# A change to a kernel

A Trainium2 kernel in Tile. Each change is traced through the code before it is run; then its result is given, and at the end why.

## The inputs

The reference program's inputs, by name, type and shape:

~~~text
x: float32 [4, 1024, 1024]
fside_BxSxS_0: float32 [4, 1024, 1024]
cond_512: float32 [4, 256]
L0_cond_w: float32 [1024]
L0_cond_u: float32 [1024]
L0_ffn_weight: float32 [1024, 1024]
L0_ffn_bias: float32 [1024]
~~~

## The kernel

This version passes the check below.

~~~python
from contextlib import ExitStack
import math
import concourse.bass as bass
import concourse.tile as tile
from concourse import mybir
from concourse.masks import make_identity
from concourse._compat import with_exitstack
F32 = mybir.dt.float32
F32R = mybir.dt.float32r
AF = mybir.ActivationFunctionType
ALU = mybir.AluOpType
AX = mybir.AxisListType
E30 = math.exp(30.0)
G_MIN = 2.0**-40
F32_MAX = 3.4028234663852886e38
@with_exitstack
def kernel_body(
    ctx: ExitStack,
    tc: tile.TileContext,
    x: bass.AP,
    kv: bass.AP,
    time_emb: bass.AP,
    w: bass.AP,
    u: bass.AP,
    weight: bass.AP,
    bias: bass.AP,
    out: bass.AP,
):
    nc = tc.nc
    P = 128
    B, T, C = x.shape
    TD = time_emb.shape[1]
    NT = T // P
    NC = C // P
    H = 512
    NH = T // H
    PER = H // P
    const = ctx.enter_context(tc.tile_pool(name="const", bufs=1))
    gpool = ctx.enter_context(tc.tile_pool(name="gpool", bufs=3 * NC))
    rows = ctx.enter_context(tc.tile_pool(name="rows", bufs=2))
    gate_rows = ctx.enter_context(tc.tile_pool(name="gate_rows", bufs=3))
    resid = ctx.enter_context(tc.tile_pool(name="resid", bufs=2))
    work = ctx.enter_context(tc.tile_pool(name="work", bufs=2))
    eu_pool = ctx.enter_context(tc.tile_pool(name="eu_pool", bufs=3))
    own = ctx.enter_context(tc.tile_pool(name="own", bufs=2))
    den_pool = ctx.enter_context(tc.tile_pool(name="den_pool", bufs=3))
    num_pool = ctx.enter_context(tc.tile_pool(name="num_pool", bufs=3))
    ps_c = ctx.enter_context(tc.tile_pool(name="ps_c", bufs=1, space=bass.MemoryType.PSUM))
    ps_k = ctx.enter_context(tc.tile_pool(name="ps_k", bufs=1, space=bass.MemoryType.PSUM))
    ps_g = ctx.enter_context(tc.tile_pool(name="ps_g", bufs=1, space=bass.MemoryType.PSUM))
    ps_o = ctx.enter_context(tc.tile_pool(name="ps_o", bufs=2, space=bass.MemoryType.PSUM))
    ps_t = ctx.enter_context(tc.tile_pool(name="ps_t", bufs=1, space=bass.MemoryType.PSUM))
    k_rows = {}
    sg_rows = {}
    x_res = {}
    x_pairs = {}
    k_ps = {}
    sg_ps = {}
    dens = {}
    nums = {}
    eus = {}
    euks = {}
    gated = {}
    inits = {}
    prods = {}
    z_sb = {}
    turned = {}
    w_rows = {}
    def log_exp_tables():
        nc.scalar.preload_act_table_set("natural_log_exp_and_others")
    def column_block(t, g):
        b, cc = divmod(g, NC)
        return t[b, :, cc * P : (cc + 1) * P].rearrange("(n p) c -> p n c", p=P)
    def load_k(g):
        t = rows.tile([P, NT, P], F32, tag="k_rows", name=f"k_rows_{g}")
        nc.sync.dma_start(out=t, in_=column_block(kv, g))
        k_rows[g] = t
    def load_gate(g):
        t = gate_rows.tile([P, NT, P], F32, tag="sg_rows", name=f"sg_rows_{g}")
        nc.sync.dma_start(out=t, in_=column_block(x, g))
        sg_rows[g] = t
    def act_gate(g):
        nc.scalar.activation(sg_rows[g], sg_rows[g], AF.Sigmoid)
    def group(q):
        b, r = divmod(q, NH * NC)
        h, oc = divmod(r, NC)
        return b, h, oc
    def pair_of(t, q):
        b, h, oc = group(q)
        return t[b, h * H : (h + 1) * H, oc * P : (oc + 2) * P].rearrange(
            "(n p) c -> p n c", p=P
        )
    def hold(q, t):
        x_pairs[q] = t
        x_res[q], x_res[q + 1] = t[:, :, :P], t[:, :, P:]
    def stage(q):
        t = resid.tile([P, PER, 2 * P], F32, tag="x_res", name=f"staged_{q}")
        hold(q, t)
    def store(q):
        nc.sync.dma_start(out=pair_of(out, q), in_=x_pairs[q])
    def add_x(b, n):
        rows = slice(n * P, (n + 1) * P)
        nc.gpsimd.dma_start(
            out=out[b, rows, :], in_=x[b, rows, :], accum_op=ALU.add, max_dma_last_dim=8192
        )
    def column(tag, *shape):
        return const.tile([P, *shape], F32, tag=tag, name=tag)
    ident = column("ident", P)
    make_identity(nc, ident)
    setup = own.tile([P, T], F32, tag="euk", name="setup")
    wub_rows = setup[: 3 * NC, :P]
    ones = setup[:B, P : 2 * P]
    emb = setup[:B, 2 * P : 2 * P + TD]
    tf_col = const.tile([B, 1], F32, tag="tf_col", name="tf_col")
    tf_diag = const.tile([B, B], F32, tag="tf_diag", name="tf_diag")
    wub = column("wub", 3, NC)
    bias_col = wub[:, 2, :]
    half = column("half", B)
    neg_s = column("neg_s", B)
    ew = column("ew", NC)
    dec0 = column("dec0", NC)
    decay = column("decay", B, NC)
    gain = column("gain", B, NC)
    inv_g = column("inv_g", B, NC)
    ln_g = column("ln_g", B, NC)
    u_g = column("u_g", B, NC)
    top = column("top", B, NC)
    floor = column("floor", B, NC)
    bank = ps_c.tile([P, H], F32, tag="bank", name="bank")
    decay_ps = bank[:, : B * NC].rearrange("p (b n) -> p b n", n=NC)
    edge = column("edge", B, NC)
    def scalars_of_batches():
        nc.vector.memset(ones, 1.0)
        nc.vector.tensor_reduce(tf_col, emb, AX.X, ALU.add)
        nc.scalar.activation(tf_col, tf_col, AF.Exp, scale=-1.0)
        nc.vector.tensor_scalar(tf_col, tf_col, 1.0, F32_MAX, ALU.add, ALU.min)
        nc.vector.reciprocal(tf_col, tf_col)
        nc.vector.tensor_scalar(tf_diag, ident[:B, :B], tf_col, None, ALU.mult)
        tf = ps_t.tile([P, B], F32, tag="turned", name="tf")
        nc.tensor.matmul(tf, ones, tf_diag, start=True, stop=True)
        return tf
    def scalars_of_channels():
        wub_ps = ps_g.tile([P, T], F32, tag="sgT", name="wub_ps")
        nc.tensor.transpose(wub_ps[:, : 3 * NC], wub_rows, ident[: 3 * NC, : 3 * NC])
        nc.vector.tensor_copy(wub, wub_ps[:, : 3 * NC].rearrange("p (i n) -> p i n", n=NC))
        nc.scalar.activation(ew, wub[:, 0, :], AF.Exp)
        nc.scalar.activation(dec0, ew, AF.Exp, scale=-1.0)
    def over_batches(t):
        return t.unsqueeze(1).to_broadcast([P, B, NC])
    def scalars_of_both(tf):
        nc.vector.tensor_scalar(half, tf, 0.5, 0.5, ALU.mult, ALU.add)
        nc.vector.tensor_mul(
            decay, over_batches(dec0), half.unsqueeze(2).to_broadcast([P, B, NC])
        )
        nc.vector.tensor_copy(decay_ps, decay)
        nc.gpsimd.tensor_scalar(gain, decay, -1.0, 1.0, ALU.mult, ALU.add)
        nc.gpsimd.tensor_scalar(edge, decay, 1.0, None, ALU.add)
        nc.gpsimd.tensor_mul(gain, gain, edge)
        nc.gpsimd.tensor_scalar(gain, gain, G_MIN, None, ALU.max)
        nc.scalar.activation(ln_g, gain, AF.Ln)
        nc.gpsimd.tensor_sub(u_g, over_batches(wub[:, 1, :]), ln_g)
    def scalars_of_own_terms():
        nc.vector.reciprocal(inv_g, gain)
        nc.gpsimd.tensor_scalar(top, inv_g, E30, None, ALU.mult)
        nc.gpsimd.tensor_mul(edge, decay, inv_g)
        nc.gpsimd.tensor_scalar(floor, inv_g, 1e-8, None, ALU.mult)
    def scalars_needed_late(tf):
        nc.vector.tensor_scalar(neg_s, tf, -0.2, -0.8, ALU.mult, ALU.add)
        nc.gpsimd.tensor_scalar(neg_s, neg_s, 1.0 / C, None, ALU.mult)
    wT = const.tile([P, NC, C], F32R, tag="wT", name="wT")
    alpha = const.tile([P, NC], F32, tag="alpha", name="alpha")
    out_scale = column("out_scale", B, NC)
    shift = const.tile([P, 1], F32, tag="shift", name="shift")
    def load_weight(oc):
        wr = resid.tile([P, C], F32, tag="x_res", name=f"w_rows_{oc}")
        nc.sync.dma_start(out=wr, in_=weight[oc * P : (oc + 1) * P, :])
        w_rows[oc] = wr
    def prepare_weight(oc):
        wr = w_rows[oc]
        for h in range(NC // PER):
            tr = ps_o.tile([P, PER, P], F32, tag="po", name=f"wtr_{oc}_{h}")
            for j in range(PER):
                ic = h * PER + j
                nc.tensor.transpose(tr[:, j, :], wr[:, ic * P : (ic + 1) * P], ident)
            nc.scalar.activation(
                wT[:, h * PER : (h + 1) * PER, oc * P : (oc + 1) * P],
                tr,
                AF.Sign,
                scale=2.0**100,
                bias=shift,
            )
        nc.scalar.activation(wr, wr, AF.Abs, accum_out=alpha[:, oc : oc + 1])
    def out_scales():
        for b in range(B):
            nc.scalar.activation(
                out_scale[:, b, :], alpha, AF.Copy, scale=neg_s[:, b : b + 1]
            )
    def pe_transpose_k(g):
        kT = ps_k.tile([P, T], F32, tag="kT", name=f"kT_{g}")
        for s in range(NT):
            nc.tensor.transpose(kT[:, s * P : (s + 1) * P], k_rows[g][:, s, :], ident)
        k_ps[g] = kT
    def pe_transpose_gate(g):
        t = ps_g.tile([P, T], F32, tag="sgT", name=f"sgT_{g}")
        for s in range(NT):
            nc.tensor.transpose(t[:, s * P : (s + 1) * P], sg_rows[g][:, s, :], ident)
        sg_ps[g] = t
    def act_exponentials(g):
        b, cc = divmod(g, NC)
        den = den_pool.tile([P, T], F32, tag="den", name=f"den_{g}")
        nc.scalar.activation(den, k_ps[g], AF.Exp)
        dens[g] = den
    def act_own_exponentials(g):
        b, cc = divmod(g, NC)
        eu = eu_pool.tile([P, T], F32, tag="eu", name=f"eu_{g}")
        nc.scalar.activation(eu, k_ps[g], AF.Exp, bias=u_g[:, b, cc : cc + 1])
        eus[g] = eu
    halves = [slice(h * H, (h + 1) * H) for h in range(NH)]
    first_rows = []
    first_ps = []
    def load_first_k():
        for h in range(NH):
            t = rows.tile([P, NT, P], F32, tag="k_rows", name="k_rows_0") if h == 0 else (
                eu_pool.tile([P, NT, P], F32, tag="eu", name="k_rows_0b")
            )
            blocks = slice(h * PER, (h + 1) * PER)
            nc.sync.dma_start(out=t[:, blocks, :], in_=column_block(kv, 0)[:, blocks, :])
            first_rows.append(t)
    def pe_transpose_first_k():
        for h, (pool, tag) in enumerate(((ps_k, "kT"), (ps_g, "sgT"))):
            t = pool.tile([P, T], F32, tag=tag, name=f"kT_0_{h}")
            for i in range(h * PER, (h + 1) * PER):
                nc.tensor.transpose(
                    t[:, i * P : (i + 1) * P], first_rows[h][:, i, :], ident
                )
            first_ps.append(t)
    def act_first_exponentials():
        dens[0] = den_pool.tile([P, T], F32, tag="den", name="den_0")
        for h, ts in enumerate(halves):
            nc.scalar.activation(dens[0][:, ts], first_ps[h][:, ts], AF.Exp)
    def first_numerator(h):
        ts = halves[h]
        if h == 0:
            nums[0] = num_pool.tile([P, T], F32, tag="num", name="num_0")
        num = nums[0]
        nc.vector.scalar_tensor_tensor(
            num[:, ts], dens[0][:, ts], E30, first_ps[h][:, ts], ALU.min, ALU.mult
        )
        nc.vector.tensor_tensor_scan(
            num[:, ts],
            decay_ps[:, 0, :1].to_broadcast([P, H]),
            num[:, ts],
            num[:, H - 1 : H] if h else 0.0,
            ALU.mult,
            ALU.add,
        )
    def first_own_terms():
        eu = eu_pool.tile([P, T], F32, tag="eu", name="eu_0")
        euk = own.tile([P, T], F32, tag="euk", name="euk_0")
        eus[0], euks[0] = eu, euk
        for h, ts in enumerate(halves):
            nc.scalar.activation(
                eu[:, ts], first_ps[h][:, ts], AF.Exp, bias=u_g[:, 0, :1]
            )
            nc.vector.scalar_tensor_tensor(
                euk[:, ts], eu[:, ts], top[:, 0, :1], first_ps[h][:, ts],
                ALU.min, ALU.mult,
            )
    def pool_clamp(g):
        nc.gpsimd.tensor_scalar(dens[g], dens[g], E30, 0.0, ALU.min, ALU.max)
    def dve_numerator_terms(g):
        num = num_pool.tile([P, T], F32, tag="num", name=f"num_{g}")
        nc.vector.scalar_tensor_tensor(num, dens[g], E30, k_ps[g], ALU.min, ALU.mult)
        nums[g] = num
    def dve_own_terms(g):
        b, cc = divmod(g, NC)
        euk = own.tile([P, T], F32, tag="euk", name=f"euk_{g}")
        nc.vector.scalar_tensor_tensor(
            euk, eus[g], top[:, b, cc : cc + 1], k_ps[g], ALU.min, ALU.mult
        )
        euks[g] = euk
    def decay_row(g):
        b, cc = divmod(g, NC)
        return decay_ps[:, b, cc : cc + 1].to_broadcast([P, T])
    def forward(g, t):
        nc.vector.tensor_tensor_scan(t, decay_row(g), t, 0.0, ALU.mult, ALU.add)
    def act_edge(g, t, which):
        b, cc = divmod(g, NC)
        init = work.tile([P, 1], F32, tag=which, name=f"{which}_{g}")
        nc.scalar.activation(
            init, t[:, T - 1 :], AF.Copy, scale=edge[:, b, cc : cc + 1]
        )
        inits[g, which] = init
    def backward(g, t, which):
        back = t[:, ::-1]
        nc.vector.tensor_tensor_scan(
            back, decay_row(g), back, inits[g, which], ALU.mult, ALU.add
        )
    def dma_own_numerator(g):
        nc.gpsimd.dma_start(out=nums[g], in_=euks[g], accum_op=ALU.add)
    def dve_denominator(g, ts=slice(0, T)):
        b, cc = divmod(g, NC)
        nc.vector.scalar_tensor_tensor(
            dens[g][:, ts], eus[g][:, ts], top[:, b, cc : cc + 1], dens[g][:, ts],
            ALU.min, ALU.add,
        )
    def floor_den(g, ts=slice(0, T), engine=nc.gpsimd):
        b, cc = divmod(g, NC)
        engine.tensor_scalar(
            dens[g][:, ts], dens[g][:, ts], F32_MAX, floor[:, b, cc : cc + 1],
            ALU.min, ALU.max,
        )
    def act_log(g, ts=slice(0, T)):
        b, cc = divmod(g, NC)
        nc.scalar.activation(
            eus[g][:, ts], dens[g][:, ts], AF.Ln, scale=gain[:, b, cc : cc + 1]
        )
    def act_reciprocal(g, ts=slice(0, T)):
        b, cc = divmod(g, NC)
        rec = eus[g][:, ts]
        nc.scalar.activation(
            rec, rec, AF.Exp, scale=-1.0, bias=ln_g[:, b, cc : cc + 1]
        )
    def den_product(g, ts=slice(0, T), engine=nc.gpsimd):
        engine.tensor_mul(dens[g][:, ts], dens[g][:, ts], eus[g][:, ts])
    def num_product(g, ts=slice(0, T), engine=nc.gpsimd):
        engine.tensor_mul(nums[g][:, ts], nums[g][:, ts], eus[g][:, ts])
    def dve_newton_gate(g, ts=slice(0, T)):
        den = dens[g][:, ts]
        nc.vector.scalar_tensor_tensor(
            den, den, -2.0, sg_ps[g][:, ts], ALU.add, ALU.mult
        )
    def gated_product(g, ts=slice(0, T), engine=nc.gpsimd):
        engine.tensor_mul(nums[g][:, ts], dens[g][:, ts], nums[g][:, ts])
    def act_hi(g, h):
        t = gpool.tile([P, 2, H], F32R, tag="gated", name=f"gated_{g}_{h}")
        nc.scalar.copy(t[:, 0, :], nums[g][:, h * H : (h + 1) * H])
        gated[divmod(g, NC) + (h,)] = t
    def lo_part(g, h, engine=nc.gpsimd):
        t = gated[divmod(g, NC) + (h,)]
        engine.tensor_sub(
            t[:, 1, :], nums[g][:, h * H : (h + 1) * H], t[:, 0, :].bitcast(F32)
        )
    def pe_product(q, blocks):
        b, h, oc = group(q)
        if q not in prods:
            prods[q] = ps_o.tile([P, H], F32, tag="po", name=f"po_{q}")
        for cc in blocks:
            for i in range(2):
                nc.tensor.matmul(
                    prods[q],
                    wT[:, cc, oc * P : (oc + 1) * P],
                    gated[b, cc, h][:, i, :],
                    start=(cc == 0 and i == 0),
                    stop=(cc == NC - 1 and i == 1),
                )
    def act_scale(q):
        b, h, oc = group(q)
        one = slice(oc, oc + 1)
        z = work.tile([P, H], F32, tag="z", name=f"z_{q}")
        nc.scalar.activation(
            z, prods[q], AF.Identity, scale=out_scale[:, b, one], bias=bias_col[:, one]
        )
        z_sb[q] = z
    def pe_turn(q):
        t = ps_t.tile([P, PER, P], F32, tag="turned", name=f"turned_{q}")
        for s in range(PER):
            nc.tensor.transpose(t[:, s, :], z_sb[q][:, s * P : (s + 1) * P], ident)
        turned[q] = t
    wide = {}
    x_rows = {}
    last = B - 1
    def load_x_rows(n, pool, tag):
        t = pool.tile([P, C], F32, tag=tag, name=f"x_rows_{n}")
        nc.sync.dma_start(out=t, in_=x[last, n * P : (n + 1) * P, :])
        x_rows[n] = t
    def pe_spread(column_of, bank, part):
        for j in range(PER):
            oc = part * PER + j
            nc.tensor.matmul(
                bank[:, j * P : (j + 1) * P],
                column_of(oc).to_broadcast([P, P]),
                ident,
                start=True,
                stop=True,
            )
    def pe_wide_product(n, part, blocks):
        h, s = divmod(n, PER)
        for cc in blocks:
            for i in range(2):
                nc.tensor.matmul(
                    wide[n, part],
                    gated[last, cc, h][:, i, s * P : (s + 1) * P],
                    wT[:, cc, part * H : (part + 1) * H],
                    start=(cc == 0 and i == 0),
                    stop=(cc == NC - 1 and i == 1),
                )
    def dve_add_bias(n):
        nc.vector.tensor_add(x_rows[n], x_rows[n], bias_rows)
    def columns(part):
        return slice(part * H, (part + 1) * H)
    def leave_wide(n, part):
        t = work.tile([P, H], F32, tag="z", name=f"wide_{n}_{part}")
        nc.vector.tensor_mul(t, wide[n, part], alpha_rows[:, columns(part)])
        xs = x_rows[n][:, columns(part)]
        nc.vector.tensor_add(xs, xs, t)
    def store_wide(n, part):
        rows = out[last, n * P : (n + 1) * P, columns(part)]
        nc.sync.dma_start(out=rows, in_=x_rows[n][:, columns(part)])
    def finish_wide(n):
        dve_add_bias(n)
        nc.sync.dma_start(out=out[last, n * P : (n + 1) * P, :], in_=x_rows[n])
    def act_leave(q):
        if q % 2 == 0:
            stage(q)
        nc.scalar.copy(x_res[q], turned[q])
        if q % 2 == 1:
            store(q - 1)
    steps = B * NC
    lag = NC + 1
    front, back = range(NC // 2), range(NC // 2, NC)
    parts = {g: [[] for _ in range(5)] for g in range(steps)}
    for g in range(lag, steps - NC + 1):
        q = 2 * (g - lag)
        parts[g][:4] = [(q, front)], [(q, back)], [(q + 1, front)], [(q + 1, back)]
    q = 2 * NH * NC
    pieces = [(i, part) for i in range(q, q + NH * NC) for part in (front, back)]
    for i, piece in enumerate(pieces):
        g, part = divmod(i + 4, 5)
        parts[steps - NC + g][part] = [piece]
    g = steps - NC + 1
    parts[g][0] = [(q, range(NC // 2, NC - 1))]
    parts[g][1].insert(0, (q, range(NC - 1, NC)))
    adds = {g: [] for g in range(steps + 1)}
    for b in range(B - 1):
        for n in range(NT):
            adds[min((b + 1) * NC + NC - 1 + n, steps)].append((b, n))
    with tc.manual_schedule():
        nc.sync.dma_start(out=emb, in_=time_emb)
        load_first_k()
        for i, v in enumerate((w, u, bias)):
            nc.scalar.dma_start(
                out=wub_rows[i * NC : (i + 1) * NC, :],
                in_=v.rearrange("(n c) -> n c", c=P),
            )
        load_k(1)
        load_gate(0)
        load_gate(1)
        nc.vector.memset(shift, 2.0**-60)
        log_exp_tables()
        tf = scalars_of_batches()
        scalars_of_channels()
        pe_transpose_first_k()
        act_first_exponentials()
        scalars_of_both(tf)
        first_numerator(0)
        scalars_of_own_terms()
        first_numerator(1)
        first_own_terms()
        scalars_needed_late(tf)
        fresh, ready, scaled, leaving = [], [], [], []
        def product(pieces):
            for q, blocks in pieces:
                pe_product(q, blocks)
                if blocks[-1] == NC - 1:
                    fresh.append(q)
        def done():
            while fresh:
                ready.append(fresh.pop(0))
        def scale():
            while ready:
                scaled.append(ready.pop(0))
                act_scale(scaled[-1])
        def turn():
            if scaled:
                leaving.append(scaled.pop(0))
                pe_turn(leaving[-1])
        def leave():
            if leaving:
                act_leave(leaving.pop(0))
        for g in range(steps):
            b, cc = divmod(g, NC)
            final = g == steps - 1
            if g + 2 < steps:
                load_k(g + 2)
                load_gate(g + 2)
            if g < NC:
                load_weight(g)
            if final:
                for n in range(2):
                    load_x_rows(n, rows, "k_rows")
                for n in range(2, 4):
                    load_x_rows(n, gate_rows, "sg_rows")
            if g > 0:
                dve_denominator(g - 1)
                dma_own_numerator(g - 1)
            for i in adds[g]:
                add_x(*i)
            scale()
            done()
            if g > 1:
                act_hi(g - 2, 0)
                act_hi(g - 2, 1)
            product(parts[g][0])
            turn()
            if g > 0:
                floor_den(g - 1)
                act_log(g - 1)
            pool_clamp(g)
            if g > 1:
                lo_part(g - 2, 0)
                lo_part(g - 2, 1)
            if g > 0:
                forward(g, nums[g])
            act_edge(g, nums[g], "edge_num")
            if g > 0:
                act_reciprocal(g - 1)
                den_product(g - 1)
            if g > 0:
                dve_own_terms(g)
            scale()
            done()
            leave()
            if 1 <= g <= NC:
                prepare_weight(g - 1)
            if g == NC:
                out_scales()
            if not final:
                pe_transpose_k(g + 1)
                act_exponentials(g + 1)
                act_own_exponentials(g + 1)
            scale()
            product(parts[g][1])
            turn()
            if final:
                alpha_rows = den_pool.tile([P, C], F32, tag="den", name="alpha_rows")
                for part in range(2):
                    spread = ps_o.tile([P, H], F32, tag="po", name=f"spread_{part}")
                    pe_spread(
                        lambda oc: out_scale[:, last, oc : oc + 1], spread, part
                    )
                    nc.scalar.copy(alpha_rows[:, part * H : (part + 1) * H], spread)
                early = ps_k.tile([P, 2, H], F32, tag="kT", name="early_k")
                for part in range(2):
                    wide[0, part] = early[:, part, :]
                pe_wide_product(0, 0, range(NC - 2))
            backward(g, nums[g], "edge_num")
            if final:
                dma_own_numerator(g)
            if g > 0:
                num_product(g - 1)
            forward(g, dens[g])
            act_edge(g, dens[g], "edge_den")
            leave()
            done()
            scale()
            product(parts[g][2])
            if g > 0:
                dve_newton_gate(g - 1)
            if g > 0 and not final:
                gated_product(g - 1)
            gates = (g + 1, g + 2) if cc % 2 == 1 and not final else ()
            if g == 0:
                gates = (0, 1)
            for i in gates:
                act_gate(i)
            if gates:
                log_exp_tables()
            pe_transpose_gate(g)
            product(parts[g][3])
            turn()
            if parts[g][4]:
                done()
            product(parts[g][4])
            if final:
                pe_wide_product(0, 1, range(NC - 2))
            leave()
            backward(g, dens[g], "edge_den")
            if not final:
                dve_numerator_terms(g + 1)
        g = steps - 1
        bias_rows = own.tile([P, C], F32, tag="euk", name="bias_rows")
        nc.sync.dma_start(out=bias_rows, in_=bias.unsqueeze(0).to_broadcast([P, C]))
        load_x_rows(4, gate_rows, "sg_rows")
        for i in adds[steps]:
            add_x(*i)
        for part in range(2):
            wide[1, part] = ps_o.tile([P, H], F32, tag="po", name=f"early_o_{part}")
            pe_wide_product(1, part, range(NC - 2))
        wide[2, 0] = ps_t.tile([P, H], F32, tag="turned", name="early_t")
        pe_wide_product(2, 0, range(NC - 2))
        wide[2, 1] = bank
        pe_wide_product(2, 1, range(NC - 2))
        for ts in halves:
            dve_denominator(g, ts)
        for ts in halves:
            floor_den(g, ts, nc.vector)
            act_log(g, ts)
        for ts in halves:
            act_reciprocal(g, ts)
        gated_product(g - 1, engine=nc.vector)
        for h in range(NH):
            act_hi(g - 1, h)
        for h, ts in enumerate(halves):
            den_product(g, ts, nc.vector)
            num_product(g, ts, nc.vector)
            dve_newton_gate(g, ts)
            gated_product(g, ts, nc.vector)
            act_hi(g, h)
            lo_part(g - 1, h, nc.vector)
            lo_part(g, h, nc.vector)
        for n in range(5, NT):
            load_x_rows(n, eu_pool, "eu")
        waiting = [(n, part) for n in range(3) for part in range(2)]
        for cc in (NC - 2, NC - 1):
            for i in waiting:
                pe_wide_product(*i, [cc])
        for i in waiting:
            leave_wide(*i)
        early = ps_g.tile([P, 2, H], F32, tag="sgT", name="early_g")
        for part in range(2):
            wide[3, part] = early[:, part, :]
            pe_wide_product(3, part, range(NC))
        for n in range(3):
            finish_wide(n)
        for part in range(2):
            leave_wide(3, part)
        finish_wide(3)
        for n in range(4, NT):
            dve_add_bias(n)
            for part in range(2):
                wide[n, part] = ps_o.tile([P, H], F32, tag="po", name=f"po_{n}_{part}")
                pe_wide_product(n, part, range(NC))
                leave_wide(n, part)
                store_wide(n, part)
_INS = [
    'x', 'fside_BxSxS_0', 'cond_512', 'L0_cond_w', 'L0_cond_u', 'L0_ffn_weight', 'L0_ffn_bias'
]
_OUTS = [((4, 1024, 1024), 'float32')]
def kernel(**inputs):
    import numpy as _np
    import concourse.bacc as _bacc
    import concourse.tile as _tile
    from concourse import mybir as _mybir
    from concourse.bass_utils import run_bass_kernel_spmd as _run
    nc = _bacc.Bacc("TRN2", target_bir_lowering=False, num_devices=1)
    arrays, args = {}, []
    for name in _INS:
        a = _np.ascontiguousarray(inputs[name])
        arrays[f"in_{name}_dram"] = a
        args.append(nc.dram_tensor(f"in_{name}_dram", a.shape, _mybir.dt.from_np(a.dtype), kind="ExternalInput").ap())
    for i, (shape, dtype) in enumerate(_OUTS):
        dt = _mybir.dt.from_np(_np.dtype(dtype))
        args.append(nc.dram_tensor(f"out_{i}_dram", shape, dt, kind="ExternalOutput").ap())
    with _tile.TileContext(nc) as tc:
        kernel_body(tc, *args)
    r = _run(nc, [arrays], core_ids=[0])
    got = tuple(r.results[0][f"out_{i}_dram"] for i in range(len(_OUTS)))
    return got[0]
~~~

## The check

Each version is built for the chip and then run in the instruction-level simulator with its race detector on. The run must end, and the outputs must be finite and agree with the reference within bounds. A version can fail by a data race, a semaphore race, a deadlock, NaN or inf, wrong values, a read of memory that it has not written, or a refusal by the build. The simulator fills memory that was never written with NaN and refuses most reads of bytes that still belong to an earlier tile. Tile gives a tile its slot at its first write; tiles of one tag take their slots in the order in which the code first writes them, while other ready work may be reordered; a deadlock over slots is found when the kernel is built.

## Change 1, to the kernel above

~~~diff
--- before.py
+++ after.py
@@ -99,7 +99,7 @@
     def store(q):
         nc.sync.dma_start(out=pair_of(out, q), in_=x_pairs[q])
     def add_x(b, n):
-        rows = slice(n * P, (n + 1) * P)
+        rows = slice(2 * n * P, 2 * (n + 1) * P)
         nc.gpsimd.dma_start(
             out=out[b, rows, :], in_=x[b, rows, :], accum_op=ALU.add, max_dma_last_dim=8192
         )
@@ -374,36 +374,53 @@
         t = pool.tile([P, C], F32, tag=tag, name=f"x_rows_{n}")
         nc.sync.dma_start(out=t, in_=x[last, n * P : (n + 1) * P, :])
         x_rows[n] = t
-    def pe_spread(column_of, bank, part):
-        for j in range(PER):
-            oc = part * PER + j
-            nc.tensor.matmul(
-                bank[:, j * P : (j + 1) * P],
-                column_of(oc).to_broadcast([P, P]),
-                ident,
-                start=True,
-                stop=True,
-            )
-    def pe_wide_product(n, part, blocks):
+    alpha_dram = nc.dram_tensor("alpha_of_last", (C,), F32, kind="Internal").ap()
+    def store_alpha():
+        nc.sync.dma_start(
+            out=alpha_dram.rearrange("(n p) -> p n", p=P), in_=out_scale[:, last, :]
+        )
+    def load_along_rows(pool, tag, name, values):
+        t = pool.tile([P, C], F32, tag=tag, name=name)
+        nc.sync.dma_start(out=t, in_=values.unsqueeze(0).to_broadcast([P, C]))
+        return t
+    def open_wide(n, part):
+        if n == 2:
+            wide[2, 0] = ps_t.tile([P, H], F32, tag="turned", name="wide_t")
+            wide[2, 1] = bank
+        elif n in (0, 3):
+            pool, tag = (ps_k, "kT") if n == 0 else (ps_g, "sgT")
+            t = pool.tile([P, 2, H], F32, tag=tag, name=f"wide_{n}")
+            wide[n, 0], wide[n, 1] = t[:, 0, :], t[:, 1, :]
+        else:
+            t = ps_o.tile([P, H], F32, tag="po", name=f"wide_{n}_{part}")
+            wide[n, part] = t
+    def pe_wide_columns(t, n, cols, blocks):
         h, s = divmod(n, PER)
         for cc in blocks:
             for i in range(2):
                 nc.tensor.matmul(
-                    wide[n, part],
+                    t,
                     gated[last, cc, h][:, i, s * P : (s + 1) * P],
-                    wT[:, cc, part * H : (part + 1) * H],
+                    wT[:, cc, cols],
                     start=(cc == 0 and i == 0),
                     stop=(cc == NC - 1 and i == 1),
                 )
+    def pe_wide_product(n, part, blocks):
+        if (n, part) not in wide:
+            open_wide(n, part)
+        pe_wide_columns(wide[n, part], n, columns(part), blocks)
     def dve_add_bias(n):
         nc.vector.tensor_add(x_rows[n], x_rows[n], bias_rows)
     def columns(part):
         return slice(part * H, (part + 1) * H)
+    def leave_columns(ps, n, cols):
+        width = cols.stop - cols.start
+        t = work.tile([P, width], F32, tag="z", name=f"wide_{n}_{cols.start}")
+        nc.vector.tensor_mul(t, ps, alpha_rows[:, cols])
+        xs = x_rows[n][:, cols]
+        nc.vector.tensor_add(xs, xs, t)
     def leave_wide(n, part):
-        t = work.tile([P, H], F32, tag="z", name=f"wide_{n}_{part}")
-        nc.vector.tensor_mul(t, wide[n, part], alpha_rows[:, columns(part)])
-        xs = x_rows[n][:, columns(part)]
-        nc.vector.tensor_add(xs, xs, t)
+        leave_columns(wide[n, part], n, columns(part))
     def store_wide(n, part):
         rows = out[last, n * P : (n + 1) * P, columns(part)]
         nc.sync.dma_start(out=rows, in_=x_rows[n][:, columns(part)])
@@ -433,8 +450,8 @@
     parts[g][1].insert(0, (q, range(NC - 1, NC)))
     adds = {g: [] for g in range(steps + 1)}
     for b in range(B - 1):
-        for n in range(NT):
-            adds[min((b + 1) * NC + NC - 1 + n, steps)].append((b, n))
+        for n in range(NT // 2):
+            adds[min((b + 2) * NC + 2 * n, steps)].append((b, n))
     with tc.manual_schedule():
         nc.sync.dma_start(out=emb, in_=time_emb)
         load_first_k()
@@ -486,7 +503,9 @@
                 load_gate(g + 2)
             if g < NC:
                 load_weight(g)
+                store_alpha()
             if final:
+                alpha_rows = load_along_rows(den_pool, "den", "alpha_rows", alpha_dram)
                 for n in range(2):
                     load_x_rows(n, rows, "k_rows")
                 for n in range(2, 4):
@@ -502,6 +521,8 @@
                 act_hi(g - 2, 0)
                 act_hi(g - 2, 1)
             product(parts[g][0])
+            if final:
+                pe_wide_product(1, 0, range(NC - 3))
             turn()
             if g > 0:
                 floor_den(g - 1)
@@ -531,19 +552,12 @@
                 act_own_exponentials(g + 1)
             scale()
             product(parts[g][1])
+            if final:
+                pe_wide_product(1, 0, range(NC - 3, NC - 2))
+                pe_wide_product(0, 0, range(NC - 2))
             turn()
             if final:
-                alpha_rows = den_pool.tile([P, C], F32, tag="den", name="alpha_rows")
-                for part in range(2):
-                    spread = ps_o.tile([P, H], F32, tag="po", name=f"spread_{part}")
-                    pe_spread(
-                        lambda oc: out_scale[:, last, oc : oc + 1], spread, part
-                    )
-                    nc.scalar.copy(alpha_rows[:, part * H : (part + 1) * H], spread)
-                early = ps_k.tile([P, 2, H], F32, tag="kT", name="early_k")
-                for part in range(2):
-                    wide[0, part] = early[:, part, :]
-                pe_wide_product(0, 0, range(NC - 2))
+                pe_wide_product(1, 1, range(NC - 2))
             backward(g, nums[g], "edge_num")
             if final:
                 dma_own_numerator(g)
@@ -579,18 +593,12 @@
             if not final:
                 dve_numerator_terms(g + 1)
         g = steps - 1
-        bias_rows = own.tile([P, C], F32, tag="euk", name="bias_rows")
-        nc.sync.dma_start(out=bias_rows, in_=bias.unsqueeze(0).to_broadcast([P, C]))
+        bias_rows = load_along_rows(own, "euk", "bias_rows", bias)
         load_x_rows(4, gate_rows, "sg_rows")
         for i in adds[steps]:
             add_x(*i)
         for part in range(2):
-            wide[1, part] = ps_o.tile([P, H], F32, tag="po", name=f"early_o_{part}")
-            pe_wide_product(1, part, range(NC - 2))
-        wide[2, 0] = ps_t.tile([P, H], F32, tag="turned", name="early_t")
-        pe_wide_product(2, 0, range(NC - 2))
-        wide[2, 1] = bank
-        pe_wide_product(2, 1, range(NC - 2))
+            pe_wide_product(2, part, range(NC - 2))
         for ts in halves:
             dve_denominator(g, ts)
         for ts in halves:
@@ -617,9 +625,7 @@
                 pe_wide_product(*i, [cc])
         for i in waiting:
             leave_wide(*i)
-        early = ps_g.tile([P, 2, H], F32, tag="sgT", name="early_g")
         for part in range(2):
-            wide[3, part] = early[:, part, :]
             pe_wide_product(3, part, range(NC))
         for n in range(3):
             finish_wide(n)
@@ -628,11 +634,24 @@
         finish_wide(3)
         for n in range(4, NT):
             dve_add_bias(n)
+            if n == NT - 1:
+                continue
             for part in range(2):
-                wide[n, part] = ps_o.tile([P, H], F32, tag="po", name=f"po_{n}_{part}")
                 pe_wide_product(n, part, range(NC))
                 leave_wide(n, part)
                 store_wide(n, part)
+        n = NT - 1
+        for cols, pool, tag in (
+            (slice(0, H), ps_o, "po"),
+            (slice(H, 3 * H // 2), ps_o, "po"),
+            (slice(3 * H // 2, C), ps_k, "kT"),
+        ):
+            bank_of = pool.tile([P, cols.stop - cols.start], F32, tag=tag, name=f"last_{cols.start}")
+            pe_wide_columns(bank_of, n, cols, range(NC))
+            leave_columns(bank_of, n, cols)
+            nc.sync.dma_start(
+                out=out[last, n * P : (n + 1) * P, cols], in_=x_rows[n][:, cols]
+            )
 _INS = [
     'x', 'fside_BxSxS_0', 'cond_512', 'L0_cond_w', 'L0_cond_u', 'L0_ffn_weight', 'L0_ffn_bias'
 ]
~~~

### Trace

1. Hunks in order.
   - `add_x`: the row slice grows from 128 to 256 rows, with DRAM `out` and `x`.
   - `pe_spread` goes. New are `alpha_dram` (DRAM, 1024 F32), `store_alpha`, `load_along_rows`, `open_wide`, `pe_wide_columns` and a new `pe_wide_product`.
   - `leave_wide` now goes through `leave_columns`, tag "z".
   - `adds`: four entries per batch, at new steps.
   - In the loop: `store_alpha()` is added after `load_weight(g)`; at the final step `alpha_rows` is loaded by DMA into tag "den".
   - `pe_wide_product(1, 0, ...)` and `(1, 1, ...)` move into the final step, tag "po"; the spread block and its ScalarE copies go.
   - Tail: `bias_rows` through the helper; the openings of `wide` move to `open_wide`; the last row block is split into 512, 256 and 256 columns over tags "po", "po", "kT".

2. Constants: B=4, T=1024, C=1024, so NT=8, NC=8, H=512, NH=2, PER=4, steps=32, lag=9, last=3.

3. `add_x`: rows are `2*n*P` to `2*(n+1)*P`, with n in 0..3. That gives 0–255, 256–511, 512–767 and 768–1023, so each row is covered once. The steps are `min((b+2)*8 + 2n, 32)`: b=0 at 16, 18, 20, 22; b=1 at 24, 26, 28, 30; b=2 all at 32.
   Are the stores of those rows issued earlier in program order? For b=0, groups q=0..7 (h=0) are multiplied at steps 9 to 12 and stored by about step 13; n=0 and n=1 follow at 16 and 18. Groups q=8..15 are multiplied at 13 to 16 and leave by about 17; n=2 comes at 20. For b=2, q=47 is multiplied at step 31 part 0 (pieces index 31, 31+4=35, divmod by 5 gives 7 and 0). It leaves inside step 31, before the adds of step 32. The accumulate is issued from GpSimd, as the Trainium skill's DMA page requires, and Tile orders it against the stores to the same bytes. This closes.

4. `open_wide` and the "po" slots (2). At step 31, `product(parts[31][0])` finishes q=47. Does the next "po" tile, `wide_1_0`, find a slot? It takes that of q=46. Group 46 finishes at step 30 part 3; `if parts[g][4]: done()` at step 30 makes it ready, and the first `scale()` of step 31 issues `act_scale(46)`. That is before the first matmul into `wide_1_0`, so there is no cycle.
   `wide_1_1` then needs the slot of q=47. After part 0, `done()` following `dve_own_terms` makes 47 ready, and the `scale()` before `product(parts[g][1])` scales it. `pe_wide_product(1, 1, ...)` is issued after that. Parts 1 to 4 of step 31 are empty, so no other "po" tile comes between. This closes.

5. Are the gated operands there for the early products? The call after part 0 uses cc 0..4 (g up to 28), and the next uses cc 5 (g=29). `act_hi(29, 0)` is above both and `lo_part(29, 0)` is above the second. For g=28 both parts were issued in step 30. The start flag is at cc=0, i=0, and the stop flag at cc=7, i=1; `(1,0)` is continued by key because `(n, part) not in wide` is false the second time. One group occupies each 512-column bank. This closes.

6. `wide[0]`: `open_wide(0, 0)` takes "kT" (2 banks) after the last reader of `kT_31`. `dve_own_terms(31)` is that reader, and it sits earlier in the step; `act_own_exponentials(31)` belongs to step 30. `wide[2]` takes "turned" after group 47 has left, and `bank`, whose `decay_ps` readers end with `backward(31, dens)`. `wide[3]` takes "sgT" after `dve_newton_gate(31)`. All of these writes follow those reads in code order. No cycle shows.

7. Last row block: n=7, and `continue` skips its loop body after `dve_add_bias(7)`. Columns 0–511, 512–767 and 768–1023 cover the row. "po" and "kT" are free again once `leave_wide` of earlier blocks has read them. Each matmul output is at most 512 F32, one bank. `leave_columns` has one PSUM input and one SBUF input on VectorE, within the rule of at most one PSUM tensor input. This closes.

8. `alpha_rows` in "den" (3 slots): the order of first writes is den_29, den_30, den_31, alpha_rows. It takes den_29's slot, whose last reader is `gated_product(29)` in step 30. The slot is free without any later work. This closes.

9. Who writes what `alpha_rows` holds? `load_along_rows(den_pool, "den", "alpha_rows", alpha_dram)` reads `alpha_dram`, which only `store_alpha` writes, from `out_scale[:, last, :]`. The writer of `out_scale` is `out_scales()`:
   `if g == NC: out_scales()`, that is, step 8.
   And the call of the store:
   `if g < NC:` / `load_weight(g)` / `store_alpha()`.
   The call is indented under `if g < NC`, so it runs at g = 0, 1, ..., 7 and never again.

10. By hand. At g=0, `load_weight(0)` is followed by `store_alpha()`; `out_scale` was created by `column("out_scale", B, NC)` with no memset and no other writer. Its slot would come only at its first write, in step 8. At g=3 the state is the same. At g=7 (last) `out_scale` still has no write; `alpha` itself gets its last column in `prepare_weight(7)` at g=8. So all eight stores read 128 x 8 F32 that nothing has written.
    Could the scheduler move the DMA behind step 8? A read written before the write is ordered before it (write after read), so reordering cannot give it the later value. Could another tile's data be there legally? `out_scale` has its own tag in a bufs=1 pool, so no earlier tile owns those bytes.

11. Consequence if the read went through: `alpha_dram` would carry NaN fill into `alpha_rows`, and `leave_columns` would multiply every output of batch 3 by it. That is a later symptom; the unwritten read comes at step 0.

12. Other new access: `alpha_dram.rearrange("(n p) -> p n", p=P)` steps the DRAM side only; the SBUF side takes its partitions from dim 0. The runs are 4 bytes long, 1024 of them, far below the 65,535 limit per engine that the Trainium skill's DMA page gives.

13. Weighing: slots, PSUM groups, row ranges and the split of the last block close. One fault is certain on every schedule: `store_alpha()` under `if g < NC` reads `out_scale` eight times before `out_scales()` at g == NC first writes it, and no later store repairs the DRAM copy. It is met at step 0 as a read of memory never written; NaN in batch 3 would be the follow-on. The forecast is a failure by an unwritten read.

Verdict before the run: it reads memory that it has not written, or goes out of bounds (chance of passing: 2 in 100).

### Result

The version read memory that it had not written, or went out of bounds.

~~~text
RuntimeError: Attempt to read data for sbuf tensor out_scale_124 (id: 25) accessed memory that's uninitialized
~~~

## Trying a fix

Steps 9 and 10 found this fault: the tensor `out_scale_124` in the message is the source of `store_alpha()`. The repair must issue that store once, behind `out_scales()` under `if g == NC`, where all columns are written and the load into `alpha_rows` is still ahead.

~~~diff
--- before.py
+++ after.py
@@ -504,5 +504,4 @@
             if g < NC:
                 load_weight(g)
-                store_alpha()
             if final:
                 alpha_rows = load_along_rows(den_pool, "den", "alpha_rows", alpha_dram)
@@ -547,4 +546,5 @@
             if g == NC:
                 out_scales()
+                store_alpha()
             if not final:
                 pe_transpose_k(g + 1)
~~~

At step 8 `out_scales()` writes all four batches of `out_scale`, and the moved store then reads only written bytes. The load at step 31 follows it in code order on the same DRAM tensor. No tile or slot is added. What remains is that the first fault stopped the run at step 0, so the DRAM dependency, the early openings of `wide` and the wider `add_x` have not yet run; their traced orders close, so a pass is likely. Chance of passing: 90 in 100.

The patched version passed the check.

The run confirms that the unwritten read is gone and that the early products, wider adds and split last block agree with the reference; the patched version was not run on a chip. The patch cures the fault, adds no order beyond the one needed and gives up no part of the change. Any point behind `out_scales()` and ahead of the load into `alpha_rows` would also serve. None of the other hunks was tested alone.

## Why change 1 failed

A `dma_start` may read the bytes of a tile only after a write of those bytes in code order; the check and the message give the rule, the code gives the order. Before the change, `pe_spread` read `out_scale` under `if final:`, long after `out_scales()`.

The output on a chip would be wrong too (not run): no store followed `out_scales()`, so `alpha_dram` would keep whatever lay in SBUF, and `leave_columns` would multiply the products of batch 3 by it.

The trace in hindsight. The forecast was right, and steps 9 and 10 decided it. Recounted, and they hold: the adds at 16, 18, 20, 22 and 24, 26, 28, 30 and 32; q = 46 finishing at step 30 part 3 and q = 47 at step 31 part 0; the "den" order ending in den_29's slot. The build came first, and a deadlock over slots is found there, so the failing run already showed that the slots of steps 4, 6 and 8 made no deadlock. It stopped before it could exercise the matmul groups and the row split of steps 5 and 7; the patched version ran them and passed. Step 10's write-after-read argument rests on Tile's dependency tracking, and the message agrees with it. The trace named no second fault, and the patched version showed none.

To carry over. When a change adds a store of a computed tile inside a stepped loop, find the step at which the bytes that the store reads are written and check that the store is issued after it, not merely beside related loads.
